# A change to a kernel

A Trainium2 kernel in raw Bass for eight cores. Each change is traced through the code before it is run; then its result is given, and at the end why.

## The inputs

From the reference program:

~~~python
kernel_name = 'mk_prb_d1_jaxref_1024_64761f'
def setup_inputs(seed: int = 0):
    np.random.seed(seed)
    _w = jnp.asarray
    def _L0_attn_setup():
        import jax, jax.numpy as jnp
        import numpy as np
        key = jax.random.key(seed)
        ks = jax.random.split(key, 5)
        B, T, D = (4, 4096, 1024)
        x = jax.random.normal(ks[0], (B, T, D), dtype=jnp.float32)
        Wqkv = jax.random.normal(ks[1], (D, 3 * D), dtype=jnp.float32) * D ** (-0.5)
        bqkv = jax.random.normal(ks[2], (3 * D,), dtype=jnp.float32) * 0.02
        Wout = jax.random.normal(ks[3], (D, D), dtype=jnp.float32) * D ** (-0.5)
        bout = jax.random.normal(ks[4], (D,), dtype=jnp.float32) * 0.02
        return {'x': x, 'Wqkv': Wqkv, 'bqkv': bqkv, 'Wout': Wout, 'bout': bout}
    _L0_attn_in = _L0_attn_setup()
    def _L0_ffn_setup():
        import jax, jax.numpy as jnp
        import numpy as np
        D_IN, D_HID = (1024, 4096)
        def _ternary(key, shape):
            return jax.random.randint(key, shape, -1, 2).astype(jnp.float32)
        def _tlin(x, w, s):
            return jnp.einsum('bsi,oi->bso', x, w) * s
        key = jax.random.key(seed)
        ks = jax.random.split(key, 12)
        inv = lambda fan: 1.0 / np.sqrt(fan).astype(np.float32)
        return {'x': jax.random.normal(ks[0], (4, 2048, D_IN), dtype=jnp.float32), 'w1_w': _ternary(ks[1], (D_HID, D_IN)), 'w1_s': jax.random.uniform(ks[2], (D_HID,), dtype=jnp.float32) * inv(D_IN), 'w2_w': _ternary(ks[3], (D_HID, D_IN)), 'w2_s': jax.random.uniform(ks[4], (D_HID,), dtype=jnp.float32) * inv(D_IN), 'h1_w': _ternary(ks[5], (D_HID, D_HID)), 'h1_s': jax.random.uniform(ks[6], (D_HID,), dtype=jnp.float32) * inv(D_HID), 'h2_w': _ternary(ks[7], (D_HID, D_HID)), 'h2_s': jax.random.uniform(ks[8], (D_HID,), dtype=jnp.float32) * inv(D_HID), 'w3_w': _ternary(ks[9], (D_IN, D_HID)), 'w3_s': jax.random.uniform(ks[10], (D_IN,), dtype=jnp.float32) * inv(D_HID)}
    _L0_ffn_in = _L0_ffn_setup()
    _d = {
        "L0_attn_x": _L0_attn_in["x"],
        "L0_attn_Wqkv": _L0_attn_in["Wqkv"],
        "L0_attn_bqkv": _L0_attn_in["bqkv"],
        "L0_attn_Wout": _L0_attn_in["Wout"],
        "L0_attn_bout": _L0_attn_in["bout"],
        "L0_ffn_w1_w": _L0_ffn_in["w1_w"],
        "L0_ffn_w1_s": _L0_ffn_in["w1_s"],
        "L0_ffn_w2_w": _L0_ffn_in["w2_w"],
        "L0_ffn_w2_s": _L0_ffn_in["w2_s"],
        "L0_ffn_h1_w": _L0_ffn_in["h1_w"],
        "L0_ffn_h1_s": _L0_ffn_in["h1_s"],
        "L0_ffn_h2_w": _L0_ffn_in["h2_w"],
        "L0_ffn_h2_s": _L0_ffn_in["h2_s"],
        "L0_ffn_w3_w": _L0_ffn_in["w3_w"],
        "L0_ffn_w3_s": _L0_ffn_in["w3_s"],
    }
    _x0 = _d["L0_attn_x"]
    _d["L0_attn_x"] = jax.random.normal(jax.random.fold_in(jax.random.key(seed), 1), (4, 4096, 1024), dtype=_x0.dtype)
    del _x0
    return _d
~~~

## The kernel

This version passes the check below. Parts that the changes do not touch are left out, as marked.

~~~python
import numpy as np
import ml_dtypes
import concourse.bass as bass
import concourse.mybir as mybir
from concourse.bass_utils import run_bass_kernel_spmd
from contextlib import ExitStack
F32 = mybir.dt.float32
BF16 = mybir.dt.bfloat16
F16 = mybir.dt.float16
AF = mybir.ActivationFunctionType
ALU = mybir.AluOpType
B, T, D, H = 4, 4096, 1024, 4096
NCORES = 8
TT = 1024
DC = D // 128
HC = H // 128
# ... lines 17 to 22 stand in the diff
OPERAND = [
    {1: 0, 2: 2, 3: 5, 4: 6, 5: 1, 6: 3, 7: 4},
    {1: 7, 2: 9, 3: 10, 4: 3, 5: 8, 6: 0, 7: 1},
# ... lines 26 to 29 left out
NR = 9
class Ring:
# ... lines 32 to 34 left out
    def add(self, key):
        self.at[key] = len(self.items)
        self.items.append(key)
def ring_order():
    ring = Ring()
    for i in range(4):
        for kind in ("k", "q", "v"):
# ... lines 42 to 44 left out
    for t in range(2):
        for u in range(16):
            ring.add(("w1", t, u))
            ring.add(("w2", t, u))
            if t == 0 and u >= WO_FROM:
                ring.add(("wo",) + divmod(u - WO_FROM, 4))
        for g in range(NG):
            for part in ("S1", "A11", "A21", "A22", "A12"):
                ring.add((part, t, g))
# ... lines 54 to 88 stand in the diff
    x_hbm = nc.dram_tensor("x_fm", [D, T], F32, kind="ExternalInput").ap()
    wqkv = nc.dram_tensor("wqkv_t", [12, 128, 2048], F32, kind="ExternalInput").ap()
    wout = nc.dram_tensor("wout_t", [4, 128, 2048], F32, kind="ExternalInput").ap()
    w1 = nc.dram_tensor("w1_t", [16, 128, 2048], F32, kind="ExternalInput").ap()
    w2 = nc.dram_tensor("w2_t", [16, 128, 2048], F32, kind="ExternalInput").ap()
# ... lines 94 to 96 left out
    consts = nc.dram_tensor("consts", [128, 168], F32, kind="ExternalInput").ap()
    ones_h = nc.dram_tensor("ones_bf", [128, 128], BF16, kind="ExternalInput").ap()
# ... lines 99 to 101 left out
    RING = ring_order()
    PLACE, BEFORE = psum_order()
    with ExitStack() as ctx:
        en = ctx.enter_context
        cst = en(nc.sbuf_tensor("cst", [128, 168], F32))
        ones_sb = en(nc.sbuf_tensor("ones_sb", [128, 128], BF16))
        kv_acc = en(nc.sbuf_tensor("kv_acc", [128, 8], F32))
        kvp = en(nc.sbuf_tensor("kvp", [128, 8], F32))
        blk = en(nc.sbuf_tensor("blk", [128, 11 * 8192], F16))
        ring = en(nc.sbuf_tensor("ring", [128, NR * 2048], F16))
        ta = en(nc.sbuf_tensor("ta", [128, 512], F32))
        tb = en(nc.sbuf_tensor("tb", [128, 512], F32))
        tu = en(nc.sbuf_tensor("tu", [128, 512], F32))
        ps = en(nc.psum_tensor("ps", [128, 4096], F32))
        BK, BV, BO, S1C, S2C, H1C, H2C, S3C = 8, 16, 24, 32, 64, 96, 128, 160
        def block(b, lo=0, n=8192):
            return blk[:, b * 8192 + lo:b * 8192 + lo + n]
        def chunk(b, c, n=1):
            return block(b, c * 512, n * 512)
        def f32_at(b, lo, n):
            return block(b, lo // 2, 2 * n).bitcast(F32)
# ... lines 123 to 128 stand in the diff
        rstd_b = f32_at(5, 8192, TT)
        rq_b = f32_at(5, 12288, TT)
        rstdn_b = f32_at(6, 0, TT)
        prod = f32_at(6, 4096, TT)
        qbuf = [block(7), block(8)]
        xn_buf = [block(9), block(10)]
        xo = [f32_at(10, j * 4096, TT) for j in range(4)]
        sil = [ta[:, :].bitcast(F16), tb[:, :].bitcast(F16)]
        pt = [f32_at(1, j * 2048, 512) for j in range(8)]
        ot = [f32_at(3, j * 2048, 512) for j in range(8)]
        quads = blk[:, :].rearrange("p (b c t) -> p b c t", b=11, c=16)
        def rows(buf, c, n=TT):
# ... lines 141 to 149 stand in the diff
        def sem(name):
            return en(nc.semaphore(name))
        s_ini = sem("s_ini")
        s_x = [sem(f"s_x{j}") for j in range(10)]
        s_w = [sem(f"s_w{j}") for j in range(NR)]
        s_xo = [sem(f"s_xo{j}") for j in range(4)]
        s_po = [sem(f"s_po{j}") for j in range(4)]
        s_save = sem("s_save")
# ... lines 158 to 186 stand in the diff
            t, g = divmod(G, NG)
            layer = 0 if g < 16 else 1 if g < 32 else 2
            return t, layer, g - LAYER_BASE[layer]
# ... lines 190 to 196 left out
            return t * 12 + layer * 4 + q + 1
        def taken(key):
            kind, i, n = key
# ... lines 200 to 210 stand in the diff
                return s_var, i + 1
            if kind == "w1":
                return s_sil, i * HC + n + 1
            if kind == "w2":
                return s_A, i * HC + n + 1
            return s_add, n + 1
# ... lines 217 to 223 stand in the diff
                return s_mm[kind], i * HC + 2 * n + 2
            if kind == "wo":
                return s_wo, i * DC + 2 * n + 2
# ... lines 227 to 230 left out
        count = [0] * NR
        for pos, (kind, _, _) in enumerate(RING.items):
# ... lines 233 to 235 left out
        def landed(eng, key):
            pos = RING.at[key]
            eng.wait_ge(s_w[pos % NR], fills[pos])
            return slot(pos)
        def weight_source(kind, i, n):
            if kind in ("k", "q", "v"):
                return wqkv[{"q": 0, "k": 4, "v": 8}[kind] + n, :, :]
            if kind in ("w1", "w2", "wo"):
                return {"w1": w1, "w2": w2, "wo": wout}[kind][n, :, :]
            quarter = ("A11", "A21", "A22", "A12").index(kind)
            layer, j = where(n)[1:]
            return (h1, h2, w3)[layer][j * 4 + quarter, :, :]
        def pool_program(po):
# ... lines 249 to 254 stand in the diff
                        po.wait_ge(s_S[2], ring_done(pos - NR)[1])
                po.dma_start(out=slot(pos), in_=weight_source(kind, i, n)).then_inc(s_w[pos % NR], 16)
        def out_rows(j, q):
            return j + (4 if q in (21, 22) else 0)
        Y = [(t, j, q) for t in range(2) for j in range(4) for q in (11, 22, 21, 12)]
        Y_AT = {key: n for n, key in enumerate(Y)}
        def y_place(t, j, q):
# ... lines 262 to 279 stand in the diff
                    sp.wait_ge(s_po[n % 4], 16 * (n // 4))
                sp.dma_start(out=xo[n % 4], in_=x_hbm[c * 128:(c + 1) * 128, t * TT:(t + 1) * TT]
# ... lines 282 to 284 left out
            for n in range(2 * DC):
                t, c = divmod(n, DC)
                sp.wait_ge(s_add, n + 1)
# ... lines 288 to 291 left out
            for j in range(4):
                sp.wait_ge(s_po[j], 64)
            def load_part(n):
                t, j, q = Y[n]
                r, col = y_place(t, j, q)
                sp.dma_start(out=pt[n % 8], in_=part_h[r, col]).then_inc(s_pt[n % 8], 16)
            for t in range(2):
                sp.wait_ge(s_P[7], group_of(t, 1, 15) + 1)
                if t == 0:
                    sp.wait_ge(s_P[2], group_of(0, 1, 15) + 1)
                    sp.dma_start(out=xn_buf[0], in_=xn1_h).then_inc(s_load, 16)
                for n in range(16 * t, 16 * t + 8):
                    load_part(n)
                for n in range(16 * t, 16 * t + 16):
                    _, j, q = Y[n]
                    r, col = y_place(t, j, q)
                    sp.wait_ge(s_y[q], t * 4 + j + 1)
                    sp.dma_start(out=out_h[r, col], in_=ot[n % 8]).then_inc(s_ot[n % 8], 16)
                    if n + 8 < 16 * t + 16:
                        load_part(n + 8)
            for j in range(8):
# ... lines 313 to 323 stand in the diff
                    pe.wait_ge(s_y[11], y_count(last))
# ... lines 325 to 373 stand in the diff
                    pe.wait_ge(s_load, 16)
                for u in range(16):
                    a = landed(pe, ("w1", t, u))
                    b = landed(pe, ("w2", t, u))
# ... lines 378 to 388 stand in the diff
                    if t == 0 and u >= WO_FROM:
                        attention_out(*divmod(u - WO_FROM, 4))
            def attention_out(s, u):
# ... lines 392 to 404 stand in the diff
            def product(k, G, w, first):
                t, layer, j = where(G)
                for kc in range(16):
                    if j == 0 and k in (1, 2, 3):
                        quad = {1: 11, 2: 21, 3: 22}[k]
                        if layer > 0:
                            pe.wait_ge(s_g[quad], t * 32 + LAYER_BASE[layer - 1] + kc + 1)
                        else:
                            pe.wait_ge(s_A, t * HC + 2 * kc + (1 if k == 1 else 2))
                    if j == 0 and k >= 4 and kc % 4 == 0:
                        pe.wait_ge(s_T[{4: 4, 5: 1, 6: 2, 7: 3}[k]], t_count(t, layer, kc // 4))
# ... lines 416 to 419 left out
            def finish(G):
                t, _, g = G // NG, 0, G % NG
# ... lines 422 to 426 left out
            def group(G):
# ... lines 428 to 450 left out
                product(2, G, landed(pe, ("A12", t, g)), False)
                pe.wait_ge(s_b, G + 1)
                pe.wait_ge(s_S[3], G + 1)
# ... lines 454 to 502 stand in the diff
                if t == 1:
                    ac.wait_ge(s_y[21], 4)
                    ac.wait_ge(s_y[12], 4)
                for n in range(HC):
                    v = t * HC + n
# ... lines 508 to 514 stand in the diff
                if layer == 2:
                    return
                n = j if q in (11, 12) else j + 16
                col = (H1C, H2C)[layer] + n
                ac.wait_ge(*after)
                if G == 0 and q == 22:
                    for r in range(4):
                        ac.wait_ge(s_po[r], 64)
                ac.activation(chunk(RESULT[layer][q], j), src, AF.Gelu,
                              scale=cst[:, col:col + 1]).then_inc(s_g[q], 1)
# ... lines 525 to 527 left out
            def group(G):
# ... lines 529 to 532 left out
                ac.wait_ge(s_P[1], G + 1)
                if g > 0:
                    if where(G - 1)[1] < 2:
                        ac.wait_ge(s_g[21], result_count(G - 1))
                    else:
                        ac.wait_ge(s_y[21], y_count(G - 1))
                else:
                    ac.wait_ge(s_A, (t + 1) * HC)
                ac.activation(ta[:, :], bank(1, G), AF.Identity).then_inc(s_a, 1)
                if g > 0:
# ... lines 543 to 598 stand in the diff
                ve.wait_ge(s_tp, j + 1)
                ve.scalar_tensor_tensor(prod, prod, 1.0, rstdn_b, ALU.mult, ALU.mult,
                                        accum_out=kvp[:, oc:oc + 1]).then_inc(s_tm, 1)
                ve.wait_ge(s_tm, j + 1)
                ve.tensor_add(kv_acc[:, oc:oc + 1], kv_acc[:, oc:oc + 1], kvp[:, oc:oc + 1]).then_inc(s_kv, 1)
            def scale_by_norm(s):
                ve.wait_ge(s_rq, s + 1)
                for oc in range(DC):
                    ve.tensor_mul(rows(qbuf[s], oc), rows(qbuf[s], oc), rq_b).then_inc(s_qs, 1)
            def scale_by_kv():
                ve.wait_ge(s_kv, 4 * DC)
                ve.wait_ge(s_qs, 2 * DC)
                for s in range(2):
                    for oc in range(DC):
                        ve.tensor_scalar(rows(qbuf[s], oc), rows(qbuf[s], oc), kv_acc[:, oc:oc + 1], None,
                                         ALU.mult).then_inc(s_qk, 1)
            def t_sum(n, t, layer, q):
                o = OPERAND[layer]
                count = t_count(t, layer, q)
                if n == 1:
                    out, a, b = o[5], o[5], o[1]
                elif n == 2:
                    ve.wait_ge(s_T[1], count)
                    out, a, b = o[6], o[3], o[5]
                elif n == 3:
                    ve.wait_ge(s_T[2], count)
                    out, a, b = o[7], o[6], o[1]
                else:
                    ve.wait_ge(s_T[2], count)
                    out, a, b = o[4], o[2], o[6]
                ve.tensor_tensor(chunk(out, 4 * q, 4), chunk(a, 4 * q, 4), chunk(b, 4 * q, 4),
                                 ALU.subtract).then_inc(s_T[n], 1)
            def gate(t):
# ... lines 632 to 644 stand in the diff
                    if t == 0 and upper and j < 8:
                        key_value(3, j)
# ... lines 647 to 658 left out
            def attention_out(first):
                for n in range(first, first + 2):
# ... lines 661 to 667 stand in the diff
                if layer < 2:
                    return
                n = Y_AT[(t, j, q)]
                col = S3C + out_rows(j, q)
                ve.wait_ge(*after)
# ... lines 673 to 675 left out
                ve.scalar_tensor_tensor(ot[n % 8], sum_ap, cst[:, col:col + 1], pt[n % 8],
                                        ALU.mult, ALU.add).then_inc(s_y[q], 1)
            def rest_22(G):
# ... lines 679 to 685 left out
                ve.tensor_tensor(tu[:, :], bank(7, G), ta[:, :], ALU.add).then_inc(s_u3, 1)
                ve.wait_ge(s_u3, G + 1)
                ve.tensor_tensor(tu[:, :], bank(5, G), tu[:, :], ALU.add).then_inc(s_c22, 1)
                output(G, 22, tu[:, :], (s_c22, G + 1))
            def rest_21_12(G):
                ve.wait_ge(s_P[4], G + 1)
                ve.tensor_tensor(ta[:, :], bank(4, G), ta[:, :], ALU.add).then_inc(s_c21, 1)
                output(G, 21, ta[:, :], (s_c21, G + 1))
                ve.wait_ge(s_P[3], G + 1)
                ve.tensor_tensor(tb[:, :], bank(3, G), tb[:, :], ALU.add).then_inc(s_c12, 1)
                output(G, 12, tb[:, :], (s_c12, G + 1))
            def group(G):
# ... lines 698 to 734 left out
                ve.tensor_tensor(tb[:, :], bank(6, G), ta[:, :], ALU.add).then_inc(s_b, 1)
# ... lines 736 to 743 left out
                ve.tensor_tensor(a12, a12, a11, ALU.subtract).then_inc(s_S[4], 1)
# ... lines 745 to 752 left out
                if g == NG - 1:
                    rest_22(G)
                    rest_21_12(G)
# ... lines 756 to 770 stand in the diff
                    group(t * NG + g)
        with nc.Block() as body:
# ... lines 773 to 778 left out
def _prep_shared(inp):
# ... lines 780 to 783 left out
    def halves(w):
        return w.reshape(2, 16, 128, -1).transpose(1, 0, 2, 3).reshape(w.shape)
# ... lines 786 to 801 left out
    consts = np.zeros((128, 168), np.float32)
# ... lines 803 to 834 left out
~~~

## The check

Each version is built for the chip and then run in the instruction-level simulator with its race detector on. The run must end, and the outputs must be finite and agree with the reference within bounds. A version can fail by a data race, a semaphore race, a deadlock, NaN or inf, wrong values, a read of memory that it has not written, or a refusal by the build. The simulator fills memory that was never written with NaN and refuses most reads of bytes that still belong to an earlier tile.

## Change 1, to the kernel above

~~~diff
--- before.py
+++ after.py
@@ -17,6 +17,9 @@
 EPS = 1e-5
 f32 = np.float32
 TILES = [2, 3, 0, 1]
+PIECES = [(0, 0, 512), (0, 512, 512), (1, 0, 1024), (2, 0, 1024), (3, 0, 1024)]
+QP = (3, 4)
+NORMS = [("k", 0), ("k", 1), ("k", 2), ("k", 3), ("q", 3), ("k", 4), ("q", 4)]
 LAYER_GROUPS = [16, 16, 4]
 LAYER_BASE = [0, 16, 32]
 NG = 36
@@ -54,35 +57,52 @@
     return ring
 def psum_order():
     place, before, last = {}, {}, {}
-    def use(key, p):
-        place[key] = p
-        before[key] = last.get(p)
-        last[p] = key
-    use(("sum", 0, 0), "B")
-    use(("ssq", 0, 0), "C")
-    for i in range(4):
+    def use(key, *banks):
+        place[key] = banks
+        before[key] = []
+        for b in banks:
+            if last.get(b) is not None and last[b] not in before[key]:
+                before[key].append(last[b])
+            last[b] = key
+    def pair(n):
+        return 2 * n, 2 * n + 1
+    def stats(p):
+        half = (p,) if p < 2 else (0, 1)
+        use(("sum", p, 0), *[2 + h for h in half])
+        use(("ssq", p, 0), *[4 + h for h in half])
+    stats(0)
+    for p, (_, lo, n) in enumerate(PIECES):
+        half = (p,) if p < 2 else (0, 1)
+        if p < 4 and p > 0:
+            stats(p + 1)
         for oc in range(DC):
-            use(("k", i, oc), "DC"[oc % 2])
-        use(("kn", i, 0), "A")
-        if i < 3:
-            use(("sum", i + 1, 0), "B")
-            use(("ssq", i + 1, 0), "C")
-        if i >= 2:
-            for oc in range(DC):
-                use(("q", i, oc), "DBC"[oc % 3])
-            use(("qn", i, 0), "A")
+            if p < 2:
+                use(("k", p, oc), (6, 7, 0, 1)[oc % 4])
+            else:
+                use(("k", p, oc), *pair((3, 0)[oc % 2]))
+            if p == 0 and oc == 3:
+                stats(1)
+        use(("kn", p, 0), *[4 + h for h in half])
         for oc in range(DC):
-            use(("v", i, oc), "DBCA"[oc % 4])
+            if p in QP:
+                use(("q", p, oc), *pair((3, 0, 1)[oc % 3]))
+        if p in QP:
+            use(("qn", p, 0), 2, 3)
+        for oc in range(DC):
+            if p < 2:
+                use(("v", p, oc), (6, 7, 0, 1)[oc % 4])
+            else:
+                use(("v", p, oc), *pair((3, 0, 2 if p in QP else 1)[oc % 3]))
     for t in range(2):
         for n in range(HC):
-            use(("w1", t, n), "BCDA"[(2 * n) % 4])
-            use(("w2", t, n), "BCDA"[(2 * n + 1) % 4])
+            use(("w1", t, n), *pair((1, 2, 3, 0)[(2 * n) % 4]))
+            use(("w2", t, n), *pair((1, 2, 3, 0)[(2 * n + 1) % 4]))
             if t == 0 and n % 2 and n // 2 >= WO_FROM:
                 m = n - 1 - 2 * WO_FROM
-                use(("wo", 0, m), "BCDA"[m % 4])
-                use(("wo", 0, m + 1), "BCDA"[(m + 1) % 4])
-        use(("st", t, 0), "A")
-        use(("st", t, 1), "B")
+                use(("wo", 0, m), *pair((1, 2, 3, 0)[m % 4]))
+                use(("wo", 0, m + 1), *pair((1, 2, 3, 0)[(m + 1) % 4]))
+        use(("st", t, 0), 0, 1)
+        use(("st", t, 1), 2, 3)
     return place, before
 def build_program():
     nc = bass.Bass("TRN2", target_bir_lowering=False, dynamic_dma_scratch_size=4096)
@@ -123,6 +143,10 @@
         xs = [blk[:, j * 2048:(j + 1) * 2048].bitcast(F32) for j in range(10)]
         xb = [block(2, 4096 + j * 1024, 1024).bitcast(BF16) for j in range(2)]
         sq = [block(2, 6144 + j * 1024, 1024).bitcast(BF16) for j in range(2)]
+        sq_odd = [block(6, 4096 + j * 1024, 1024).bitcast(BF16) for j in range(2)]
+        kp = [block(6, 6144 + j * 1024, 1024).bitcast(BF16) for j in range(2)]
+        kp += [ta[:, :].bitcast(BF16), tb[:, :].bitcast(BF16)]
+        kp_odd = tu[:, :].bitcast(BF16)
         kbuf, vbuf = block(3), block(4)
         tmp_f = f32_at(5, 0, TT)
         u_b = f32_at(5, 4096, TT)
@@ -141,9 +165,17 @@
             return buf[:, c * n:(c + 1) * n]
         def slot(pos, n=2048):
             return ring[:, (pos % NR) * 2048:(pos % NR) * 2048 + n]
-        def wide(p, h=None):
-            base = "ABCD".index(p) * 1024
-            return ps[:, base:base + 1024] if h is None else ps[:, base + h * 512:base + (h + 1) * 512]
+        def area(key):
+            banks = PLACE[key]
+            return ps[:, banks[0] * 512:(banks[-1] + 1) * 512]
+        def halves(key):
+            return [ps[:, b * 512:(b + 1) * 512] for b in PLACE[key]]
+        def seg(ap, p):
+            _, lo, n = PIECES[p]
+            return ap[:, lo:lo + n]
+        def steps(ap, p):
+            _, lo, n = PIECES[p]
+            return [ap[:, c:c + 512] for c in range(lo, lo + n, 512)]
         def bank(k, G):
             n = {1: 0, 2: 0, 6: 1, 7: 1, 4: 1}.get(k, 2 + G % 2)
             return ps[:, n * 512:(n + 1) * 512]
@@ -158,29 +190,40 @@
         s_load = sem("s_load")
         s_pt = [sem(f"s_pt{j}") for j in range(8)]
         s_ot = [sem(f"s_ot{j}") for j in range(8)]
-        s_sum, s_nrm, s_wo = sem("s_sum"), sem("s_nrm"), sem("s_wo")
+        s_sum, s_ssq, s_nrm, s_wo = sem("s_sum"), sem("s_ssq"), sem("s_nrm"), sem("s_wo")
         s_mm = {kind: sem("s_mm_" + kind) for kind in ("k", "q", "v", "w1", "w2")}
         s_P = {k: sem(f"s_P{k}") for k in range(1, 8)}
         s_take = {kind: sem("s_take_" + kind) for kind in ("k", "q", "v")}
-        s_sq, s_u2, s_ln, s_rstd = sem("s_sq"), sem("s_u2"), sem("s_ln"), sem("s_rstd")
+        s_sqx, s_sqk = sem("s_sqx"), sem("s_sqk")
+        s_u2, s_ln, s_rstd = sem("s_u2"), sem("s_ln"), sem("s_rstd")
         s_kln, s_rk, s_qln, s_rq = sem("s_kln"), sem("s_rk"), sem("s_qln"), sem("s_rq")
         s_sil, s_a = sem("s_sil"), sem("s_a")
         s_g = {q: sem(f"s_g{q}") for q in (11, 12, 21, 22)}
         s_set, s_xb, s_mean, s_var, s_ub = sem("s_set"), sem("s_xb"), sem("s_mean"), sem("s_var"), sem("s_ub")
+        s_sqp, s_kp = sem("s_sqp"), sem("s_kp")
         s_na, s_xn, s_tp, s_tm, s_kv = sem("s_na"), sem("s_xn"), sem("s_tp"), sem("s_tm"), sem("s_kv")
         s_qs, s_qk, s_A, s_add = sem("s_qs"), sem("s_qk"), sem("s_A"), sem("s_add")
         s_S = {n: sem(f"s_S{n}") for n in range(1, 5)}
         s_T = {n: sem(f"s_T{n}") for n in range(1, 5)}
         s_b, s_u3, s_c22, s_c21, s_c12 = sem("s_b"), sem("s_u3"), sem("s_c22"), sem("s_c21"), sem("s_c12")
         s_y = {q: sem(f"s_y{q}") for q in (11, 12, 21, 22)}
-        SQ = {}
-        for c in range(DC):
-            SQ[("x", 0, c)] = len(SQ)
-        for i in range(4):
-            for kind, j in (("k", i), ("x", i + 1), ("q", i)):
-                if (kind == "x" and j < 4) or (kind == "q" and i >= 2) or kind == "k":
-                    for c in range(DC):
-                        SQ[(kind, j, c)] = len(SQ)
+        X_FILL = {}
+        count = [0] * 10
+        for p in range(5):
+            for c in range(DC):
+                if p < 2:
+                    X_FILL[(p, c)] = c - c % 2, 16 * (p + 1)
+                    count[c] = 32 * (c % 2 == 0)
+                else:
+                    j = ((p - 1) * DC + c) % 10
+                    count[j] += 16
+                    X_FILL[(p, c)] = j, count[j]
+        def x_slot(p, c):
+            return xs[(PIECES[p][0] * DC + c) % 10]
+        def x_landed(eng, p, c):
+            j, value = X_FILL[(p, c)]
+            eng.wait_ge(s_x[j], value)
+            return seg(x_slot(p, c), p)
         def group_of(t, layer, j):
             return t * NG + LAYER_BASE[layer] + j
         def where(G):
@@ -200,11 +243,11 @@
             if kind in ("k", "v"):
                 return s_take[kind], i * DC + n + 1
             if kind == "q":
-                return s_take["q"], (i - 2) * DC + n + 1
+                return s_take["q"], (i - 3) * DC + n + 1
             if kind == "kn":
                 return s_kln, i + 1
             if kind == "qn":
-                return s_qln, i - 1
+                return s_qln, i - 2
             if kind == "sum":
                 return s_mean, i + 1
             if kind == "ssq":
@@ -217,7 +260,7 @@
         def ring_done(pos):
             kind, i, n = RING.items[pos]
             if kind in ("k", "v"):
-                return s_mm[kind], i * DC + 2 * n + 2
+                return s_mm[kind], (i + 1) * DC + 2 * n + 2
             if kind == "q":
                 return s_mm["q"], (i - 2) * DC + 2 * n + 2
             if kind in ("w1", "w2"):
@@ -249,6 +292,10 @@
             for pos, (kind, i, n) in enumerate(RING.items):
                 if kind == "S1":
                     continue
+                if pos == 0:
+                    po.wait_ge(s_x[2], 16)
+                if pos == 2:
+                    po.wait_ge(s_x[4], 32)
                 if pos >= NR:
                     po.wait_ge(*ring_done(pos - NR))
                     if RING.items[pos - NR][0] == "S1":
@@ -262,18 +309,29 @@
             r, col = out_rows(j, q), t * TT + (512 if q in (12, 22) else 0)
             return slice(r * 128, (r + 1) * 128), slice(col, col + 512)
         def sp_program(sp):
-            sp.dma_start(out=cst[:, :], in_=consts).then_inc(s_ini, 16)
             sp.dma_start(out=ones_sb[:, :], in_=ones_h).then_inc(s_ini, 16)
-            for n in range(4 * DC):
-                i, c = divmod(n, DC)
-                if n >= 10:
-                    sp.wait_ge(s_xn, n - 9)
-                sp.dma_start(out=xs[n % 10], in_=x_hbm[c * 128:(c + 1) * 128, TILES[i] * TT:(TILES[i] + 1) * TT]
-                             ).then_inc(s_x[n % 10], 16)
-            sp.wait_ge(s_xn, 4 * DC)
+            for p in range(2):
+                if p == 1:
+                    sp.dma_start(out=cst[:, :], in_=consts).then_inc(s_ini, 16)
+                    sp.wait_ge(s_x[4], 16)
+                t0 = TILES[0] * TT + p * 512
+                for c in range(0, DC, 2):
+                    sp.dma_start(out=blk[:, c * 2048:(c + 2) * 2048].bitcast(F32).rearrange("p (c t) -> p c t", c=2)
+                                 [:, :, p * 512:(p + 1) * 512],
+                                 in_=x_hbm[c * 128:(c + 2) * 128, t0:t0 + 512].rearrange("(c p) t -> p c t", c=2)
+                                 ).then_inc(s_x[c], 16)
+            for p in range(2, 5):
+                i = PIECES[p][0]
+                for c in range(DC):
+                    n = i * DC + c
+                    if n >= 10:
+                        sp.wait_ge(s_xn, n - 9 + DC)
+                    sp.dma_start(out=xs[n % 10], in_=x_hbm[c * 128:(c + 1) * 128, TILES[i] * TT:(TILES[i] + 1) * TT]
+                                 ).then_inc(s_x[n % 10], 16)
+            sp.wait_ge(s_xn, 5 * DC)
             sp.dma_start(out=xn1_h, in_=xn_buf[1]).then_inc(s_save, 16)
             sp.wait_ge(s_save, 16)
-            sp.wait_ge(s_mm["v"], 4 * DC)
+            sp.wait_ge(s_mm["v"], 5 * DC)
             def load_x(n):
                 t, c = divmod(n, DC)
                 if n >= 4:
@@ -313,11 +371,11 @@
                 sp.wait_ge(s_ot[j], 64)
         def pe_program(pe):
             def room(key):
-                if BEFORE[key] is not None:
-                    if BEFORE[key][0] == "st":
-                        products_taken(BEFORE[key])
+                for old in BEFORE[key]:
+                    if old[0] == "st":
+                        products_taken(old)
                     else:
-                        pe.wait_ge(*taken(BEFORE[key]))
+                        pe.wait_ge(*taken(old))
             def products_taken(key):
                 last = group_of(key[1], 2, 3)
                 if key[2] == 0:
@@ -325,49 +383,51 @@
                     pe.wait_ge(s_c21, last + 1)
                 else:
                     pe.wait_ge(s_c12, last + 1)
-            def norm_mm(p, key, first, last):
-                n = SQ[key]
-                pe.wait_ge(s_sq, n + 1)
-                for h in range(2):
-                    m = pe.matmul(wide(p, h), ones_sb[:, :], sq[n % 2][:, h * 512:(h + 1) * 512],
-                                  start=first, stop=last)
+            def stat_pair(p, j):
+                J = p * 4 + j
+                if j == 0:
+                    room(("sum", p, 0))
+                    room(("ssq", p, 0))
+                pe.wait_ge(s_xb, J + 1)
+                for out, src in zip(halves(("sum", p, 0)), steps(xb[J % 2], p)):
+                    m = pe.matmul(out, ones_sb[:, :], src, start=(j == 0), stop=(j == 3))
+                m.then_inc(s_sum, 1)
+                pe.wait_ge(s_sqp, J + 1)
+                for out, src in zip(halves(("ssq", p, 0)), steps(sq[J % 2], p)):
+                    m = pe.matmul(out, ones_sb[:, :], src, start=(j == 0), stop=(j == 3))
+                m.then_inc(s_ssq, 1)
+            def norm_pair(kind, p, j):
+                key = (kind + "n", p, 0)
+                if j == 0:
+                    room(key)
+                J = NORMS.index((kind, p)) * 4 + j
+                pe.wait_ge(s_kp, J + 1)
+                for out, src in zip(halves(key), steps(kp[j], p)):
+                    m = pe.matmul(out, ones_sb[:, :], src, start=(j == 0), stop=(j == 3))
                 m.then_inc(s_nrm, 1)
-            def stats(i):
-                room(("sum", i, 0))
-                room(("ssq", i, 0))
-                for c in range(DC + 2):
-                    if c >= 2:
-                        norm_mm("C", ("x", i, c - 2), c == 2, c == DC + 1)
-                    if c < DC:
-                        k = i * DC + c
-                        pe.wait_ge(s_xb, k + 1)
-                        for h in range(2):
-                            m = pe.matmul(wide("B", h), ones_sb[:, :], xb[k % 2][:, h * 512:(h + 1) * 512],
-                                          start=(c == 0), stop=(c == DC - 1))
-                        m.then_inc(s_sum, 1)
-            def proj(kind, i, normed):
-                xn = xn_buf[i % 2]
-                if normed:
-                    room((kind + "n", i, 0))
-                for u in range(4):
-                    w = landed(pe, (kind, i, u))
-                    for jo in range(2):
-                        oc = 2 * u + jo
-                        p = PLACE[(kind, i, oc)]
-                        room((kind, i, oc))
-                        for kc in range(DC):
-                            if oc == 0 and kind == "k":
-                                pe.wait_ge(s_xn, i * DC + kc + 1)
-                            for h in range(2):
-                                m = pe.matmul(wide(p, h), w[:, kc * 256 + jo * 128:kc * 256 + (jo + 1) * 128],
-                                              rows(xn, kc)[:, h * 512:(h + 1) * 512],
-                                              start=(kc == 0), stop=(kc == DC - 1))
-                        m.then_inc(s_mm[kind], 1)
-                        if normed and oc >= 2:
-                            norm_mm("A", (kind, i, oc - 2), oc == 2, False)
-                if normed:
-                    norm_mm("A", (kind, i, DC - 2), False, False)
-                    norm_mm("A", (kind, i, DC - 1), False, True)
+            def out_tile(kind, p, oc):
+                i = PIECES[p][0]
+                w = landed(pe, (kind, i, oc // 2))
+                room((kind, p, oc))
+                for kc in range(DC):
+                    if oc == 0 and kind == "k":
+                        pe.wait_ge(s_xn, p * DC + kc + 1)
+                    lo = kc * 256 + oc % 2 * 128
+                    for out, src in zip(halves((kind, p, oc)), steps(rows(xn_buf[i % 2], kc), p)):
+                        m = pe.matmul(out, w[:, lo:lo + 128], src, start=(kc == 0), stop=(kc == DC - 1))
+                m.then_inc(s_mm[kind], 1)
+            def first_tiles():
+                for oc in range(4):
+                    room(("k", 0, oc))
+                w = [landed(pe, ("k", 0, oc // 2)) for oc in range(4)]
+                for kc in range(DC):
+                    pe.wait_ge(s_xn, kc + 1)
+                    for oc in range(4):
+                        lo = kc * 256 + oc % 2 * 128
+                        m = pe.matmul(halves(("k", 0, oc))[0], w[oc][:, lo:lo + 128],
+                                      steps(rows(xn_buf[0], kc), 0)[0], start=(kc == 0), stop=(kc == DC - 1))
+                        if kc == DC - 1:
+                            m.then_inc(s_mm["k"], 1)
             def hidden1(t):
                 xn = xn_buf[0]
                 if t == 1:
@@ -378,11 +438,11 @@
                     for jo in range(2):
                         n = 2 * u + jo
                         for kind, w in (("w1", a), ("w2", b)):
-                            p = PLACE[(kind, t, n)]
+                            p = halves((kind, t, n))
                             room((kind, t, n))
                             for kc in range(DC):
                                 for h in range(2):
-                                    m = pe.matmul(wide(p, h), w[:, kc * 256 + jo * 128:kc * 256 + (jo + 1) * 128],
+                                    m = pe.matmul(p[h], w[:, kc * 256 + jo * 128:kc * 256 + (jo + 1) * 128],
                                                   rows(xn, kc)[:, h * 512:(h + 1) * 512],
                                                   start=(kc == 0), stop=(kc == DC - 1))
                             m.then_inc(s_mm[kind], 1)
@@ -392,13 +452,13 @@
                 w = landed(pe, ("wo", s, u))
                 for jo in range(2):
                     n = s * DC + 2 * u + jo
-                    p = PLACE[("wo", 0, n)]
+                    p = halves(("wo", 0, n))
                     room(("wo", 0, n))
                     for kc in range(DC):
                         if u == 0 and jo == 0:
                             pe.wait_ge(s_qk, s * DC + kc + 1)
                         for h in range(2):
-                            m = pe.matmul(wide(p, h), w[:, kc * 256 + jo * 128:kc * 256 + (jo + 1) * 128],
+                            m = pe.matmul(p[h], w[:, kc * 256 + jo * 128:kc * 256 + (jo + 1) * 128],
                                           rows(qbuf[s], kc)[:, h * 512:(h + 1) * 512],
                                           start=(kc == 0), stop=(kc == DC - 1))
                     m.then_inc(s_wo, 1)
@@ -454,49 +514,85 @@
                 product(7, G, slot(RING.at[("A21", t, g)]), False)
                 if g == NG - 1:
                     finish(G)
-            pe.wait_ge(s_ini, 32)
-            stats(0)
-            for i in range(4):
-                proj("k", i, True)
-                if i < 3:
-                    stats(i + 1)
-                if i >= 2:
-                    proj("q", i, True)
-                proj("v", i, False)
+            pe.wait_ge(s_ini, 16)
+            for j in range(4):
+                stat_pair(0, j)
+            first_tiles()
+            stat_pair(1, 0)
+            stat_pair(1, 1)
+            for oc in range(4, DC):
+                out_tile("k", 0, oc)
+                if oc < 6:
+                    stat_pair(1, oc - 2)
+            for oc in range(DC):
+                out_tile("v", 0, oc)
+                if oc >= 4:
+                    norm_pair("k", 0, oc - 4)
+            for p in range(1, 5):
+                for oc in range(DC):
+                    out_tile("k", p, oc)
+                    if p < 4 and oc % 2:
+                        stat_pair(p + 1, oc // 2)
+                normed = "k"
+                if p in QP:
+                    for oc in range(DC):
+                        out_tile("q", p, oc)
+                        if oc < 4:
+                            norm_pair("k", p, oc)
+                    normed = "q"
+                for oc in range(DC):
+                    out_tile("v", p, oc)
+                    if oc < 4:
+                        norm_pair(normed, p, oc)
             for t in range(2):
                 hidden1(t)
                 for g in range(NG):
                     group(t * NG + g)
         def act_program(ac):
-            def square(key, src_ap, after):
-                n = SQ[key]
-                ac.wait_ge(*after)
-                if n >= 2:
-                    ac.wait_ge(s_nrm, n - 1)
-                ac.activation(sq[n % 2], src_ap, AF.Square).then_inc(s_sq, 1)
-            def stats(i):
-                for c in range(DC):
-                    k = i * DC + c
-                    square(("x", i, c), xb[k % 2], (s_xb, k + 1))
-                ac.wait_ge(s_mean, i + 1)
-                ac.activation(u_b, tmp_f, AF.Square).then_inc(s_u2, 1)
-                ac.wait_ge(s_var, i + 1)
-                ac.activation(rstd_b, rstd_b, AF.Ln, bias=f32(EPS)).then_inc(s_ln, 1)
-                ac.wait_ge(s_ln, i + 1)
-                ac.activation(rstd_b, rstd_b, AF.Exp, scale=f32(-0.5)).then_inc(s_rstd, 1)
-            def take(kind, i, dst, bias0):
-                for oc in range(DC):
-                    value = (i - 2 if kind == "q" else i) * DC + oc + 1
-                    if kind in ("k", "v") and i > 0:
-                        ac.wait_ge(s_tp, (i - 1) * DC + oc + 1)
-                    ac.wait_ge(s_mm[kind], value)
-                    ac.activation(rows(dst, oc), wide(PLACE[(kind, i, oc)]), AF.Identity,
-                                  bias=cst[:, bias0 + oc:bias0 + oc + 1]).then_inc(s_take[kind], 1)
-                    if kind != "v":
-                        square((kind, i, oc), rows(dst, oc), (s_take[kind], value))
-            def inverse_norm(key, dst, s_mid, s_out, value):
-                ac.wait_ge(s_nrm, SQ[key] + 1)
-                ac.activation(dst, wide("A"), AF.Ln).then_inc(s_mid, 1)
+            def square_x(p, c):
+                J = p * 4 + c // 2
+                src = x_landed(ac, p, c)
+                if c % 2 == 0 and J >= 2:
+                    ac.wait_ge(s_ssq, J - 1)
+                out = sq_odd[J % 2] if c % 2 else sq[J % 2]
+                ac.activation(seg(out, p), src, AF.Square).then_inc(s_sqx, 1)
+            def rstd(p):
+                mean, r, u = seg(tmp_f, p), seg(rstd_b, p), seg(u_b, p)
+                ac.wait_ge(s_mean, p + 1)
+                ac.activation(u, mean, AF.Square).then_inc(s_u2, 1)
+                ac.wait_ge(s_var, p + 1)
+                ac.activation(r, r, AF.Ln, bias=f32(EPS)).then_inc(s_ln, 1)
+                ac.wait_ge(s_ln, p + 1)
+                ac.activation(r, r, AF.Exp, scale=f32(-0.5)).then_inc(s_rstd, 1)
+            def take(kind, p, oc):
+                i = PIECES[p][0]
+                dst, bias0, value = {"k": (kbuf, BK, p * DC + oc + 1), "v": (vbuf, BV, p * DC + oc + 1),
+                                     "q": (qbuf[i - 2], 0, (p - 3) * DC + oc + 1)}[kind]
+                dst = seg(rows(dst, oc), p)
+                if kind != "q" and i > 0:
+                    ac.wait_ge(s_tp, (i - 1) * DC + oc + 1)
+                ac.wait_ge(s_mm[kind], value)
+                ac.activation(dst, area((kind, p, oc)), AF.Identity,
+                              bias=cst[:, bias0 + oc:bias0 + oc + 1]).then_inc(s_take[kind], 1)
+                if kind == "v":
+                    return
+                n, j = NORMS.index((kind, p)), oc // 2
+                if oc % 2 == 0 and n > 0:
+                    ac.wait_ge(s_nrm, n * 4 + j - 3)
+                if oc % 2 and n * 4 + j > 0:
+                    ac.wait_ge(s_kp, n * 4 + j)
+                ac.wait_ge(s_take[kind], value)
+                ac.activation(seg(kp_odd if oc % 2 else kp[j], p), dst, AF.Square).then_inc(s_sqk, 1)
+            def inverse_norm(kind, p):
+                dst, s_mid, s_out, value = {"k": (rstdn_b, s_kln, s_rk, p + 1),
+                                            "q": (rq_b, s_qln, s_rq, p - 2)}[kind]
+                dst = seg(dst, p)
+                if kind == "k" and p > 1:
+                    ac.wait_ge(s_kv, PIECES[p][0] * DC)
+                if kind == "q" and p > 3:
+                    ac.wait_ge(s_qs, DC)
+                ac.wait_ge(s_nrm, NORMS.index((kind, p)) * 4 + 4)
+                ac.activation(dst, area((kind + "n", p, 0)), AF.Ln).then_inc(s_mid, 1)
                 ac.wait_ge(s_mid, value)
                 ac.activation(dst, dst, AF.Exp, scale=f32(-0.5)).then_inc(s_out, 1)
             def gate(t):
@@ -508,7 +604,7 @@
                     ac.wait_ge(s_mm["w1"], v + 1)
                     if n > 1:
                         ac.wait_ge(s_A, v - 1)
-                    ac.activation(sil[n % 2], wide(PLACE[("w1", t, n)]), AF.Silu,
+                    ac.activation(sil[n % 2], area(("w1", t, n)), AF.Silu,
                                   scale=cst[:, S1C + n:S1C + n + 1]).then_inc(s_sil, 1)
             def results(G, q, src, after):
                 t, layer, j = where(G)
@@ -543,56 +639,83 @@
                     results(G - 1, 12, tb[:, :], (s_c12, G))
                 results(G, 11, bank(1, G), (s_P[2], G + 1))
             ac.wait_ge(s_ini, 32)
-            stats(0)
-            for i in range(4):
-                take("k", i, kbuf, BK)
-                if i > 0:
-                    ac.wait_ge(s_kv, i * DC)
-                inverse_norm(("k", i, DC - 1), rstdn_b, s_kln, s_rk, i + 1)
-                if i < 3:
-                    stats(i + 1)
-                if i >= 2:
-                    take("q", i, qbuf[i - 2], 0)
-                    if i == 3:
-                        ac.wait_ge(s_qs, DC)
-                    inverse_norm(("q", i, DC - 1), rq_b, s_qln, s_rq, i - 1)
-                take("v", i, vbuf, BV)
+            for c in range(DC):
+                square_x(0, c)
+            rstd(0)
+            for c in range(DC):
+                square_x(1, c)
+            for oc in range(DC):
+                if oc == 4:
+                    rstd(1)
+                take("k", 0, oc)
+            for oc in range(DC):
+                take("v", 0, oc)
+            inverse_norm("k", 0)
+            for p in range(1, 5):
+                for oc in range(DC):
+                    take("k", p, oc)
+                    if p < 4:
+                        square_x(p + 1, oc)
+                if p < 4:
+                    rstd(p + 1)
+                normed = "k"
+                if p in QP:
+                    for oc in range(DC):
+                        take("q", p, oc)
+                        if oc == 4:
+                            inverse_norm("k", p)
+                    normed = "q"
+                for oc in range(DC):
+                    take("v", p, oc)
+                    if oc == 4:
+                        inverse_norm(normed, p)
             for t in range(2):
                 gate(t)
                 for g in range(NG):
                     group(t * NG + g)
         def dve_program(ve):
-            def stats(i):
-                for c in range(DC):
-                    k = i * DC + c
-                    ve.wait_ge(s_x[k % 10], 16 * (k // 10 + 1))
-                    if k >= 2:
-                        ve.wait_ge(s_sum, k - 1)
-                        ve.wait_ge(s_sq, SQ[("x",) + divmod(k - 2, DC)] + 1)
-                    ve.tensor_copy(xb[k % 2], xs[k % 10]).then_inc(s_xb, 1)
-                ve.wait_ge(s_nrm, SQ[("x", i, DC - 1)] + 1)
-                if i:
-                    ve.wait_ge(s_xn, i * DC)
-                ve.tensor_scalar(tmp_f, wide("B"), float(1.0 / D), None, ALU.mult).then_inc(s_mean, 1)
-                ve.wait_ge(s_u2, i + 1)
-                ve.scalar_tensor_tensor(rstd_b, wide("C"), float(1.0 / D), u_b,
+            def stat_pair(p, j):
+                J = p * 4 + j
+                a = x_landed(ve, p, 2 * j)
+                b = x_landed(ve, p, 2 * j + 1)
+                if J >= 2:
+                    ve.wait_ge(s_sum, J - 1)
+                ve.tensor_tensor(seg(xb[J % 2], p), a, b, ALU.add).then_inc(s_xb, 1)
+                ve.wait_ge(s_sqx, p * DC + 2 * j + 2)
+                ve.tensor_tensor(seg(sq[J % 2], p), seg(sq[J % 2], p), seg(sq_odd[J % 2], p),
+                                 ALU.add).then_inc(s_sqp, 1)
+            def norm_pair(kind, p, j):
+                n = NORMS.index((kind, p))
+                ve.wait_ge(s_sqk, n * DC + 2 * j + 2)
+                ve.tensor_tensor(seg(kp[j], p), seg(kp[j], p), seg(kp_odd, p), ALU.add).then_inc(s_kp, 1)
+            def rstd(p):
+                mean, r, u = seg(tmp_f, p), seg(rstd_b, p), seg(u_b, p)
+                ve.wait_ge(s_sum, p * 4 + 4)
+                if p:
+                    ve.wait_ge(s_xn, p * DC)
+                ve.tensor_scalar(mean, area(("sum", p, 0)), float(1.0 / D), None, ALU.mult).then_inc(s_mean, 1)
+                ve.wait_ge(s_ssq, p * 4 + 4)
+                ve.wait_ge(s_u2, p + 1)
+                ve.scalar_tensor_tensor(r, area(("ssq", p, 0)), float(1.0 / D), u,
                                         ALU.mult, ALU.subtract).then_inc(s_var, 1)
-                ve.wait_ge(s_rstd, i + 1)
-                ve.tensor_mul(u_b, tmp_f, rstd_b).then_inc(s_ub, 1)
-                ve.wait_ge(s_ub, i + 1)
-                if i >= 2:
-                    ve.wait_ge(s_mm["v"], (i - 1) * DC)
-                for c in range(DC):
-                    k = i * DC + c
-                    ve.tensor_mul(xs[k % 10], xs[k % 10], rstd_b).then_inc(s_na, 1)
-                    ve.wait_ge(s_na, k + 1)
-                    ve.tensor_tensor(rows(xn_buf[i % 2], c), xs[k % 10], u_b, ALU.subtract).then_inc(s_xn, 1)
+                ve.wait_ge(s_rstd, p + 1)
+                ve.tensor_mul(u, mean, r).then_inc(s_ub, 1)
+                ve.wait_ge(s_ub, p + 1)
+                if p >= 3:
+                    ve.wait_ge(s_mm["v"], (p - 1) * DC)
+            def normalise(p, c):
+                k = p * DC + c
+                a = seg(x_slot(p, c), p)
+                ve.tensor_mul(a, a, seg(rstd_b, p)).then_inc(s_na, 1)
+                ve.wait_ge(s_na, k + 1)
+                ve.tensor_tensor(seg(rows(xn_buf[PIECES[p][0] % 2], c), p), a, seg(u_b, p),
+                                 ALU.subtract).then_inc(s_xn, 1)
             def key_value(i, oc):
                 j = i * DC + oc
                 if oc == 0:
-                    ve.wait_ge(s_rk, i + 1)
-                ve.wait_ge(s_take["k"], j + 1)
-                ve.wait_ge(s_take["v"], j + 1)
+                    ve.wait_ge(s_rk, i + 2)
+                ve.wait_ge(s_take["k"], j + 1 + DC)
+                ve.wait_ge(s_take["v"], j + 1 + DC)
                 if j:
                     ve.wait_ge(s_tm, j)
                 ve.tensor_mul(prod, rows(kbuf, oc), rows(vbuf, oc)).then_inc(s_tp, 1)
@@ -632,13 +755,12 @@
                 for n in range(HC):
                     v = t * HC + n
                     j, upper = divmod(n, 2)
-                    p = PLACE[("w2", t, n)]
                     ve.wait_ge(s_mm["w2"], v + 1)
                     ve.wait_ge(s_sil, v + 1)
                     o = OPERAND[0]
                     two = (o[2], o[3]) if upper else (o[1], o[5])
                     ve.scalar_tensor_tensor(quads[:, two[0]:two[1] + 1:two[1] - two[0], j, :],
-                                            wide(p).rearrange("p (h t) -> p h t", h=2),
+                                            area(("w2", t, n)).rearrange("p (h t) -> p h t", h=2),
                                             cst[:, S2C + n:S2C + n + 1],
                                             sil[n % 2].rearrange("p (h t) -> p h t", h=2),
                                             ALU.mult, ALU.mult).then_inc(s_A, 1)
@@ -661,7 +783,7 @@
                     ve.wait_ge(s_wo, n + 1)
                     ve.wait_ge(s_xo[n % 4], 16 * (n // 4 + 1))
                     c = n % DC
-                    ve.scalar_tensor_tensor(xo[n % 4], wide(PLACE[("wo", 0, n)]), cst[:, BO + c:BO + c + 1],
+                    ve.scalar_tensor_tensor(xo[n % 4], area(("wo", 0, n)), cst[:, BO + c:BO + c + 1],
                                             xo[n % 4], ALU.add, ALU.add).then_inc(s_add, 1)
             def output(G, q, sum_ap, after):
                 t, layer, j = where(G)
@@ -756,15 +878,35 @@
             ve.memset(kv_acc[:, :], 0.0).then_inc(s_set, 1)
             ve.wait_ge(s_set, 1)
             ve.wait_ge(s_ini, 32)
-            stats(0)
-            for i in range(4):
-                if i < 3:
-                    stats(i + 1)
-                if i >= 2:
-                    scale_by_norm(i - 2)
-                if i < 3:
-                    for oc in range(DC):
-                        key_value(i, oc)
+            for j in range(4):
+                stat_pair(0, j)
+            rstd(0)
+            for c in range(DC):
+                normalise(0, c)
+                if c % 2:
+                    stat_pair(1, c // 2)
+            rstd(1)
+            for c in range(DC):
+                normalise(1, c)
+                if c % 2:
+                    norm_pair("k", 0, c // 2)
+            for p in range(1, 5):
+                for oc in range(DC):
+                    if p > 1:
+                        key_value(p - 2, oc)
+                    if oc % 2:
+                        if p < 4:
+                            stat_pair(p + 1, oc // 2)
+                        norm_pair("k", p, oc // 2)
+                if p < 4:
+                    rstd(p + 1)
+                for c in range(DC):
+                    if p < 4:
+                        normalise(p + 1, c)
+                    if p in QP and c % 2:
+                        norm_pair("q", p, c // 2)
+                if p in QP:
+                    scale_by_norm(p - 3)
             for t in range(2):
                 gate(t)
                 for g in range(NG):
~~~

### Trace

1. The diff, hunk by hunk.
 - Constants: `PIECES` splits tile 0 into two 512-column pieces. `QP` and `NORMS` are added.
 - `psum_order`: keys hold bank tuples, and `BEFORE` becomes a list.
 - Buffers: `sq_odd` and `kp[0:2]` go in block 6; `kp[2:4]` and `kp_odd` alias `ta`, `tb`, `tu`.
 - Helpers: `area`, `halves`, `seg`, `steps`.
 - Semaphores: `s_ssq`, `s_sqx`, `s_sqk`, `s_sqp`, `s_kp` are added, `s_sq` goes; `X_FILL` gives the `s_x` counts.
 - `taken` and `ring_done`: offsets for five pieces.
 - Pool: waits on `s_x[2]` and `s_x[4]` at ring positions 0 and 2.
 - SP: ones first, paired x loads for tile 0, `consts` between the pieces.
 - PE: `stat_pair`, `norm_pair`, `out_tile`, `first_tiles`, a new main order, and a wait of `s_ini` 16.
 - ACT: `square_x`, `rstd`, `take`, `inverse_norm`, a new main order.
 - DVE: pair sums, `rstd`, `normalise`, `key_value` offsets, a new main order.

2. Space. In block 6, `rstdn_b` takes elements 0..2047 and `prod` 2048..4095 (`lo // 2`, `2 * n`). `sq_odd` takes 4096..6143 and `kp[0:2]` 6144..8191. Nothing overlaps. `ta`, `tb` and `tu` hold 512 F32, which is 1024 BF16, the size of one `kp` tile. No allocation is added.

3. x slots. Pieces 0 and 1 use slots c and c+1 on `s_x[c]` (c even), values 16 and 32. Piece 2 has n=8..15. n=10 goes to slot 0, waits `s_xn` >= 9 (piece 1, c=0), and its fill value is 48. n=16 goes to slot 6 and waits 15 (piece 1, c=6). n=18 goes to slot 8 and waits 17 (piece 2, c=0). `X_FILL` agrees: slot 1 gets 16, slot 8 gets 16 then 32. Does ACT still read a slot when DVE scales it in place? `stat_pair(p, 3)` waits `s_sqx` p*8+8 before any `normalise(p, ...)`, so those reads are finished.

4. Early semaphores. SP issues ones with `s_ini` +16, four x loads, then `consts` with `s_ini` +16, and no wait stands between the two `s_ini` DMAs. PE runs `pe.wait_ge(s_ini, 16)`. Can increments of `consts` count toward 16 while part of ones is outstanding? The Trainium skill, in "DMA: Bandwidth & Descriptors", says completion is not FIFO per issuing engine and that two in-flight DMAs sharing a semaphore can pass such a wait early. `consts` is issued only after four x loads, so this needs a straggler in the ones load, but no wait excludes it. `s_x[6]` is alike: piece 1 is issued after only `s_x[4]` >= 16, while ACT and DVE wait `s_x[6]` >= 16 for piece 0. Both are possible semaphore races.

5. First statistics. For p=0, DVE makes `xb` sums and ACT squares c=0..7. Square J=2 waits `s_ssq` >= 1. PE `stat_pair(0, 0)` needs `s_xb` 1 and `s_sqp` 1, which DVE gives from `s_sqx` 2. J=3 waits `s_ssq` 2. This runs through. In `rstd(0)`, DVE gives `s_mean` 1, ACT gives `s_u2` 1, DVE `s_var` 1, ACT `s_rstd` 1, DVE `s_ub` 1. No cycle arises.

6. Piece 1 squares. ACT does `square_x(1, 0..7)` next. J=4..7 wait `s_ssq` 3..6. PE gives 3 and 4 from `stat_pair(0, 2..3)`, and 5 and 6 from `stat_pair(1, 0)` and `(1, 1)` after `first_tiles`. `first_tiles` needs `s_xn` 8. DVE interleaves `normalise(0, c)` with `stat_pair(1, c//2)`: after c=5 it enters `stat_pair(1, 2)`, J=6, waiting `s_sum` 5. PE gives `s_sum` 5 only in `stat_pair(1, 0)`, after `first_tiles`, which needs `s_xn` >= 8. DVE has issued normalise for c=0..5 only, so `s_xn` is 6. The conditions to weigh are exactly these:
 - DVE: `if J >= 2: ve.wait_ge(s_sum, J - 1)` with J = 1*4+2 = 6 gives 5.
 - `s_sum` counts one per pair: 4 after piece 0, 5 after `stat_pair(1, 0)`.
 - PE: `first_tiles` comes before it and holds `pe.wait_ge(s_xn, kc + 1)` up to 8.

 Could another engine supply either count? `s_sum` is incremented only in PE `stat_pair`, `s_xn` only in DVE `normalise`. DVE at J=6 waits for PE's fifth pair; PE waits for `s_xn` 7, whose instruction stands behind DVE's wait. This is a cycle on every schedule.

7. The same place, checked for an escape. J=4 (after c=1) waits `s_sum` 3, and J=5 (after c=3) waits 4; both are met by piece 0. J=6 is thus the first to need a piece 1 product. The buffer is `xb[J % 2]`, so `xb[0]` was filled by J=4 and must be read by PE before J=6; the wait is a real dependency and its count is right. PE's printed order is four `stat_pair(0, j)`, `first_tiles()`, `stat_pair(1, 0)`. In `first_tiles`, `room` for k 0..3 covers banks 6, 7, 0, 1 with no earlier key, and then the kc loop stops at kc=6. The cycle stands.

8. A second place, behind the first. In ACT's take of k for piece 0, `if oc % 2 and n * 4 + j > 0: ac.wait_ge(s_kp, n * 4 + j)` at oc=3 has n=0 and j=1, so it waits `s_kp` 1. DVE gives that in `norm_pair("k", 0, 0)`, which follows `rstd(1)`. DVE's `rstd(1)` waits `s_u2` >= 2. ACT's `rstd(1)`, the source of that count, is called at oc == 4, after the oc=3 take. ACT waits for DVE and DVE for ACT: another cycle with no free order. `kp_odd` is a single buffer, so this wait too guards a real reuse.

9. Later places, briefly. `key_value(0, oc)` waits `s_take` values 9+oc, which are piece 1's takes, and `s_rk` 2; both are right. `rstd(3)` waits `s_mm["v"]` 16, which covers both pieces that read `xn_buf[0]`, and `rstd(4)` waits 24. `ring_done` for k and v gives (i+1)*8+2n+2, correct because tile 0's weights stay until piece 1. V(0) and k(1) reuse slots 0..7 of nine, and position 9 waits for piece 1's k tiles. PE reaches those after v of piece 0, at positions 8..11 (q is absent for tile 0 if the omitted ring lines keep the old schedule). v 0..3 then sit at positions 4..7, inside the first nine slots, so they need no refill.

10. Weighing. The shared counts on `s_ini` and `s_x` can be met by mixed increments, but only if a DMA straggles or the detector treats same-queue DMAs as unordered. The stop at DVE's `s_sum` 5 against PE's `s_xn` 7 is certain, and the ACT/DVE cycle over `s_kp` and `s_u2` would stop the run as well. The forecast is a hang during tile 0, with a semaphore race as the lesser possibility.

Verdict before the run: it deadlocks (chance of passing: 3 in 100).

### Result

The version failed with a semaphore race.

~~~text
SemaphoreRace: PE (I-281) waits for semaphore $100 s_ini >= 16, which can be met by SP (I-46) (incremented it to 16) and also by SP (I-51) (incremented it to 32): on hardware the wait may pass after either.
~~~

## Trying a fix

Step 4 found this: PE (I-281) can reach s_ini >= 16 through SP (I-46), ones, or SP (I-51), consts. Ones needs its own semaphore; piece 1 loads must follow their s_x[c] predecessor. Steps 6 and 8 name real cycles behind it, cured by reordering DVE pairs and ACT rstd(1).

~~~diff
--- before.py
+++ after.py
@@ -183,4 +183,5 @@
             return en(nc.semaphore(name))
         s_ini = sem("s_ini")
+        s_ones = sem("s_ones")
         s_x = [sem(f"s_x{j}") for j in range(10)]
         s_w = [sem(f"s_w{j}") for j in range(NR)]
@@ -310,5 +311,5 @@
             return slice(r * 128, (r + 1) * 128), slice(col, col + 512)
         def sp_program(sp):
-            sp.dma_start(out=ones_sb[:, :], in_=ones_h).then_inc(s_ini, 16)
+            sp.dma_start(out=ones_sb[:, :], in_=ones_h).then_inc(s_ones, 16)
             for p in range(2):
                 if p == 1:
@@ -317,4 +318,6 @@
                 t0 = TILES[0] * TT + p * 512
                 for c in range(0, DC, 2):
+                    if p == 1:
+                        sp.wait_ge(s_x[c], 16)
                     sp.dma_start(out=blk[:, c * 2048:(c + 2) * 2048].bitcast(F32).rearrange("p (c t) -> p c t", c=2)
                                  [:, :, p * 512:(p + 1) * 512],
@@ -515,5 +518,5 @@
                 if g == NG - 1:
                     finish(G)
-            pe.wait_ge(s_ini, 16)
+            pe.wait_ge(s_ones, 16)
             for j in range(4):
                 stat_pair(0, j)
@@ -639,5 +642,5 @@
                     results(G - 1, 12, tb[:, :], (s_c12, G))
                 results(G, 11, bank(1, G), (s_P[2], G + 1))
-            ac.wait_ge(s_ini, 32)
+            ac.wait_ge(s_ini, 16)
             for c in range(DC):
                 square_x(0, c)
@@ -646,5 +649,5 @@
                 square_x(1, c)
             for oc in range(DC):
-                if oc == 4:
+                if oc == 3:
                     rstd(1)
                 take("k", 0, oc)
@@ -878,5 +881,5 @@
             ve.memset(kv_acc[:, :], 0.0).then_inc(s_set, 1)
             ve.wait_ge(s_set, 1)
-            ve.wait_ge(s_ini, 32)
+            ve.wait_ge(s_ini, 16)
             for j in range(4):
                 stat_pair(0, j)
@@ -884,6 +887,8 @@
             for c in range(DC):
                 normalise(0, c)
-                if c % 2:
+                if c in (1, 3):
                     stat_pair(1, c // 2)
+            stat_pair(1, 2)
+            stat_pair(1, 3)
             rstd(1)
             for c in range(DC):
~~~

Each early count now has one possible source. DVE reaches s_xn 8 before it waits for s_sum 5, so first_tiles can finish. ACT has taken k 0 to 2 before rstd(1), which frees the banks PE needs for s_sum 8, and s_kp 1 is awaited only later. One more semaphore should fit. The remaining risk is an ordering fault in the later pieces or in left-out lines, which the counts read so far do not show. Chance of passing: 80 in 100.

The patched version passed the check.

The run confirms that `s_ones`, the waits on `s_x[c]` and both reorderings pass together (not run on a chip); no hunk was tested alone. The shared counts are cured. The patch gives up part of an overlap: each piece 1 load waits for its piece 0 load, and DVE's `stat_pair(1, 2)` follows all of `normalise(0, c)`. ACT's wait for `consts` could move down to its first `take`.

## Why change 1 failed

Where two DMAs in flight share a semaphore, an increment that a wait does not count is safe only when it is ordered after the wait or after the increments that the wait counted. The message bears that out, and the Trainium skill's "DMA: Bandwidth & Descriptors" says that a partial count on a semaphore shared by two DMAs in flight does not tell which bytes landed. Before the change PE waited for 32, the sum of both. On a chip early completions of `consts` could fill the count and PE's wait could pass before ones has fully landed (not run), though PE's first matmul also waits for `s_xb`, which DVE raises only after its own wait of `s_ini` >= 32.

The trace in hindsight. Step 4 found the exact pair and cited the right page. Step 10 went wrong: it ranked the pair below the hang because it would need "a DMA straggles". It assumed without checking that a certain hang is met before a possible race. The detector judges ordering, not luck, and `pe.wait_ge(s_ini, 16)` is PE's first instruction in the body, whereas a hang shows only once every engine has stopped.

The two cycles of steps 6 and 8 do follow from the printed code, though no run shows them: the patched version has neither. Its `stat_pair(1, 2)` and `stat_pair(1, 3)` on DVE come after the loop over `normalise(0, c)`, and ACT's `rstd(1)` runs at `oc == 3`, before that take. Step 4's sibling, the even `s_x` shared by pieces 0 and 1, is ordered there by `sp.wait_ge(s_x[c], 16)`. Whether the checker would have flagged it was not run.

Step 9 says that PE reaches positions 8 to 11 after v of piece 0. It is after v of piece 1, since pieces 0 and 1 share tile 0's weights. Its words "V(0) and k(1) reuse slots 0..7 of nine" are false too, and the end of the same step contradicts them. On the step's own reading of the left-out ring lines, v of tile 0, at positions 4..7, is the first use of slots 4..7. Then k of tile 1, at positions 8..11, takes slot 8 for the first time and reuses only slots 0, 1 and 2.

To carry over. When a change lowers a wait from the full sum of several DMAs on one semaphore to a part of it, check that each DMA that the wait no longer counts is ordered after that wait or after the increments that it still counts. If one is ordered after neither, expect the race report at that early wait, ahead of a hang met further on.
